# A change to a kernel

A Trainium2 kernel in Tile. Each change is traced through the code before it is run; then its result is given, and at the end why.

## The reference

~~~python
import numpy as np
import jax
import jax.numpy as jnp
def _softmax(x, axis=-1):
    return jax.nn.softmax(x, axis=axis)
def _gelu(x):
    return jax.nn.gelu(x, approximate=True)
def _silu(x):
    return jax.nn.silu(x)
def _sigmoid(x):
    return jax.nn.sigmoid(x)
def _layernorm(x, axis=-1, eps=1e-5):
    m = jnp.mean(x, axis=axis, keepdims=True)
    v = jnp.var(x, axis=axis, keepdims=True)
    return (x - m) / jnp.sqrt(v + eps)
def _scatter_add(tgt, idx, src, axis=0):
    return tgt.at[idx].add(src)
def _segment_sum(src, seg, n):
    return jax.ops.segment_sum(src, seg, n)
kernel_name = 'mk_adj_resnorm_d2_adj_256_a33416'
def setup_inputs(seed: int = 0):
    np.random.seed(seed)
    _w = jnp.asarray
    def _rec_inputs():
        import jax
        import jax.numpy as jnp
        _gk = jax.random.key(seed)
        x = -0.0005207 + 1.001 * jax.random.normal(jax.random.fold_in(_gk, 1), (3327, 256), jnp.float32)
        _a = jax.random.bernoulli(jax.random.fold_in(_gk, 2), 0.00120228, (3327, 3327))
        _af = _a.astype(jnp.float32)
        adj = _af
        return x, adj
    x, adj = _rec_inputs()
    def _L0_gnn_setup():
        import jax, jax.numpy as jnp
        import numpy as np
        NEG_INF = -9000000000000000.0
        ALPHA = 0.2
        key = jax.random.key(seed)
        ks = jax.random.split(key, 8)
        N, F = (8192, 256)
        h = jax.random.normal(ks[0], (N, F), dtype=jnp.float32)
        adj = jax.random.randint(ks[1], (N, N), 0, 2).astype(jnp.float32)
        W = jax.random.normal(ks[2], (F, F), dtype=jnp.float32) * 0.05
        a = jax.random.normal(ks[3], (2 * F, 1), dtype=jnp.float32) * 0.05
        w_ih = jax.random.normal(ks[4], (3 * F, F), dtype=jnp.float32) * 0.05
        w_hh = jax.random.normal(ks[5], (3 * F, F), dtype=jnp.float32) * 0.05
        b_ih = jax.random.normal(ks[6], (3 * F,), dtype=jnp.float32) * 0.05
        b_hh = jax.random.normal(ks[7], (3 * F,), dtype=jnp.float32) * 0.05
        return {'h': h, 'adj': adj, 'W': W, 'a': a, 'w_ih': w_ih, 'w_hh': w_hh, 'b_ih': b_ih, 'b_hh': b_hh}
    _L0_gnn_all = _L0_gnn_setup()
    _L0_gnn_in = {k: v for k, v in _L0_gnn_all.items() if k in ('W', 'a', 'w_ih', 'w_hh', 'b_ih', 'b_hh', )}
    del _L0_gnn_all
    def _L1_gnn_setup():
        import jax, jax.numpy as jnp
        import numpy as np
        D_IN = 256
        D_ATTN = 64
        STEPS = 2
        TOP_P = 0.9
        TAU = 1.0
        LN_EPS = 1e-05
        N_NODES = 8192
        def _top_p_attention(X, W1, W2, W3):
            q = X @ W1.T @ W2.T
            k = X @ W3.T
            logits = q @ k.T / TAU
            probs = jax.nn.softmax(logits, axis=-1)
            idx = jnp.argsort(-probs, axis=-1)
            sp = jnp.take_along_axis(probs, idx, axis=-1)
            cs = jnp.cumsum(sp, axis=-1)
            keep_sorted = cs - sp < TOP_P
            rows = jnp.arange(probs.shape[0])[:, None]
            mask = jnp.zeros(probs.shape, dtype=bool).at[rows, idx].set(keep_sorted)
            A = probs * mask
            return A / jnp.maximum(A.sum(-1, keepdims=True), 1e-12)
        key = jax.random.key(seed)
        ks = jax.random.split(key, 8)
        N, d, da, steps = (N_NODES, D_IN, D_ATTN, STEPS)
        X = jax.random.normal(ks[0], (N, d), dtype=jnp.float32)
        S = jax.random.uniform(ks[1], (N, N), dtype=jnp.float32)
        W1 = jax.random.normal(ks[2], (da, d), dtype=jnp.float32) / np.sqrt(d)
        W2 = jax.random.normal(ks[3], (da, da), dtype=jnp.float32) / np.sqrt(da)
        W3 = jax.random.normal(ks[4], (da, d), dtype=jnp.float32) / np.sqrt(d)
        U1 = jax.random.normal(ks[5], (steps, d, d), dtype=jnp.float32) / np.sqrt(d)
        U2 = jax.random.normal(ks[6], (steps, d, d), dtype=jnp.float32) / np.sqrt(d)
        ln_g = jnp.ones((d,), dtype=jnp.float32)
        ln_b = jnp.zeros((d,), dtype=jnp.float32)
        return {'X': X, 'S': S, 'W1': W1, 'W2': W2, 'W3': W3, 'U1': U1, 'U2': U2, 'ln_g': ln_g, 'ln_b': ln_b}
    _L1_gnn_all = _L1_gnn_setup()
    _L1_gnn_in = {k: v for k, v in _L1_gnn_all.items() if k in ('W1', 'W2', 'W3', 'U1', 'U2', 'ln_g', 'ln_b', )}
    del _L1_gnn_all
    return {
        "x": x,
        "adj": adj,
        "L0_gnn_W": _L0_gnn_in["W"],
        "L0_gnn_a": _L0_gnn_in["a"],
        "L0_gnn_w_ih": _L0_gnn_in["w_ih"],
        "L0_gnn_w_hh": _L0_gnn_in["w_hh"],
        "L0_gnn_b_ih": _L0_gnn_in["b_ih"],
        "L0_gnn_b_hh": _L0_gnn_in["b_hh"],
        "L1_gnn_W1": _L1_gnn_in["W1"],
        "L1_gnn_W2": _L1_gnn_in["W2"],
        "L1_gnn_W3": _L1_gnn_in["W3"],
        "L1_gnn_U1": _L1_gnn_in["U1"],
        "L1_gnn_U2": _L1_gnn_in["U2"],
        "L1_gnn_ln_g": _L1_gnn_in["ln_g"],
        "L1_gnn_ln_b": _L1_gnn_in["ln_b"],
    }
def reference(x, adj, L0_gnn_W, L0_gnn_a, L0_gnn_w_ih, L0_gnn_w_hh, L0_gnn_b_ih, L0_gnn_b_hh, L1_gnn_W1, L1_gnn_W2, L1_gnn_W3, L1_gnn_U1, L1_gnn_U2, L1_gnn_ln_g, L1_gnn_ln_b):
    import jax
    import jax.numpy as jnp
    def _L0_gnn_ref(h, adj, W, a, w_ih, w_hh, b_ih, b_hh):
        import jax, jax.numpy as jnp
        import numpy as np
        NEG_INF = -9000000000000000.0
        ALPHA = 0.2
        F_out = W.shape[1]
        Wh = h @ W
        src = Wh @ a[:F_out]
        dst = Wh @ a[F_out:]
        e = jax.nn.leaky_relu(src + dst.T, ALPHA)
        att = jnp.where(adj > 0, e, NEG_INF)
        att = jax.nn.softmax(att, axis=1)
        h_prime = att @ Wh
        gi = h_prime @ w_ih.T + b_ih
        gh = h @ w_hh.T + b_hh
        i_r, i_z, i_n = jnp.split(gi, 3, axis=1)
        h_r, h_z, h_n = jnp.split(gh, 3, axis=1)
        r = jax.nn.sigmoid(i_r + h_r)
        z = jax.nn.sigmoid(i_z + h_z)
        n = jnp.tanh(i_n + r * h_n)
        return (1.0 - z) * n + z * h
    def _L1_gnn_ref(X, S, W1, W2, W3, U1, U2, ln_g, ln_b):
        import jax, jax.numpy as jnp
        import numpy as np
        D_IN = 256
        D_ATTN = 64
        STEPS = 2
        TOP_P = 0.9
        TAU = 1.0
        LN_EPS = 1e-05
        N_NODES = 8192
        def _top_p_attention(X, W1, W2, W3):
            q = X @ W1.T @ W2.T
            k = X @ W3.T
            logits = q @ k.T / TAU
            probs = jax.nn.softmax(logits, axis=-1)
            idx = jnp.argsort(-probs, axis=-1)
            sp = jnp.take_along_axis(probs, idx, axis=-1)
            cs = jnp.cumsum(sp, axis=-1)
            keep_sorted = cs - sp < TOP_P
            rows = jnp.arange(probs.shape[0])[:, None]
            mask = jnp.zeros(probs.shape, dtype=bool).at[rows, idx].set(keep_sorted)
            A = probs * mask
            return A / jnp.maximum(A.sum(-1, keepdims=True), 1e-12)
        N = X.shape[0]
        R = S + jnp.eye(N, dtype=X.dtype)
        R = R / R.sum(-1, keepdims=True)
        Z = jnp.zeros_like(X)
        Xf = X
        Xa = X
        for n in range(STEPS):
            A = _top_p_attention(Xa, W1, W2, W3)
            Xf = R @ Xf
            Xa = A @ Xa
            Z = Z + Xf @ U1[n].T + Xa @ U2[n].T
        h = X + Z
        mu = h.mean(-1, keepdims=True)
        var = jnp.mean((h - mu) ** 2, axis=-1, keepdims=True)
        return (h - mu) / jnp.sqrt(var + LN_EPS) * ln_g + ln_b
    x = _layernorm(x + _L0_gnn_ref(x, adj, L0_gnn_W, L0_gnn_a, L0_gnn_w_ih, L0_gnn_w_hh, L0_gnn_b_ih, L0_gnn_b_hh), axis=-1)
    x = _layernorm(x + _L1_gnn_ref(x, adj, L1_gnn_W1, L1_gnn_W2, L1_gnn_W3, L1_gnn_U1, L1_gnn_U2, L1_gnn_ln_g, L1_gnn_ln_b), axis=-1)
    return x
~~~

## The kernel

This version passes the check below. Parts that the changes do not touch are left out, as marked.

~~~python
from contextlib import ExitStack
import concourse.bass as bass
import concourse.tile as tile
from concourse import mybir
from concourse.masks import make_identity
from concourse._compat import with_exitstack
F32 = mybir.dt.float32
BF16 = mybir.dt.bfloat16
AF = mybir.ActivationFunctionType
ALU = mybir.AluOpType
AX = mybir.AxisListType
PSUM = bass.MemoryType.PSUM
P = 128
N = 3327
D = 256
DC = D // P
DA = 64
NT = (N + P - 1) // P
TAIL = N - (NT - 1) * P
STEPS = 2
NEG_INF = -9000000000000000.0
# ... lines 22 to 27 stand in the diff
def rows(t):
    return TAIL if t == NT - 1 else P
def cols(t):
    return slice(t * P, t * P + rows(t))
def load_rows(nc, dst, src, cuts):
    for a, b in zip(cuts[:-1], cuts[1:]):
        nc.sync.dma_start(dst[:, a:b, :], src[a * P : b * P, :].rearrange("(t p) d -> p t d", p=P))
    nc.sync.dma_start(dst[:TAIL, NT - 1, :], src[(NT - 1) * P : N, :])
def layer0(tc, ident, x1a, x, adj, W, WT, a, wihT, whhT, b_ih, b_hh):
    nc = tc.nc
    with ExitStack() as ctx:
        keep = ctx.enter_context(tc.tile_pool(name="l0keep", bufs=1))
        xs = keep.tile([P, NT, D], F32, name="xs")
        load_rows(nc, xs, x, (0, 5, 15, NT - 1))
        W_sb = keep.tile([P, DC, D + 1], F32, name="W_sb")
        nc.scalar.dma_start(W_sb[:, :, :D], W.rearrange("(c p) d -> p c d", p=P))
        WT_sb = keep.tile([P, DC, D], F32, name="WT_sb")
        nc.scalar.dma_start(WT_sb, WT.rearrange("(c p) d -> p c d", p=P))
        a_sb = keep.tile([P, 2 * DC], F32, name="a_sb")
        nc.scalar.dma_start(a_sb, a.rearrange("(c p) o -> p (c o)", p=P))
        wih_sb = keep.tile([P, DC, 3 * D], F32, name="wih_sb")
        nc.scalar.dma_start(wih_sb, wihT.rearrange("(c p) d -> p c d", p=P))
        whh_sb = keep.tile([P, DC, 3 * D], F32, name="whh_sb")
        nc.scalar.dma_start(whh_sb, whhT.rearrange("(c p) d -> p c d", p=P))
        bih_sb = keep.tile([P, 3 * D], F32, name="bih_sb")
        nc.scalar.dma_start(bih_sb, b_ih.partition_broadcast(P))
        bhh_sb = keep.tile([P, 3 * D], F32, name="bhh_sb")
        nc.scalar.dma_start(bhh_sb, b_hh.partition_broadcast(P))
        brz_sb = keep.tile([P, 2 * D], F32, name="brz_sb")
        nc.vector.tensor_tensor(brz_sb, bih_sb[:, : 2 * D], bhh_sb[:, : 2 * D], ALU.add)
        xT = keep.tile([P, DC, N], F32, name="xT")
        with ExitStack() as actx:
            att = actx.enter_context(tc.tile_pool(name="att", bufs=1))
            work = actx.enter_context(tc.tile_pool(name="attw", bufs=2))
            pp = actx.enter_context(tc.tile_pool(name="attp", bufs=2, space=PSUM))
            Wh = att.tile([P, NT, D], F32, name="Wh")
            dst_b = att.tile([P, N], F32, name="dst_b")
            src = att.tile([P, NT], F32, name="src")
            ones = att.tile([P, P], F32, name="ones")
            nc.vector.memset(ones, 1.0)
            wdst = att.tile([P, DC, P], F32, name="wdst")
            for c in range(DC):
                pa = pp.tile([P, 512], F32, tag="small", name=f"pa{c}")
# ... lines 71 to 86 left out
                pw = pp.tile([P, 512], F32, tag="small", name=f"pw{t}")
# ... lines 88 to 95 left out
                pd = pp.tile([P, 512], F32, tag="small", name=f"pd{s}")
# ... lines 97 to 101 left out
            for t in range(NT):
# ... lines 103 to 110 left out
                nmax = work.tile([P, 1], F32, tag="nmax", name=f"nmax{t}")
                nc.vector.tensor_reduce(nmax[:r], e[:r], AX.X, ALU.max, negate=True)
                ssum = work.tile([P, 1], F32, tag="ssum", name=f"ssum{t}")
# ... lines 114 to 116 left out
                acc = pp.tile([P, D], F32, tag="acc", name=f"acc{t}")
                product(nc, acc, e, Wh, D, r, ident, pp, work, f"a{t}")
                nc.scalar.activation(x1a[:r, t, :D], acc[:r], AF.Copy, scale=rs[:r])
        with ExitStack() as gctx:
            g1 = gctx.enter_context(tc.tile_pool(name="gru1", bufs=1))
            gw = gctx.enter_context(tc.tile_pool(name="gruw", bufs=3))
# ... lines 123 to 125 left out
            for t in range(NT):
                r = rows(t)
                ph = gp.tile([P, DC, P], F32, tag="ph", name=f"ph{t}")
                for c in range(DC):
                    nc.tensor.transpose(ph[:, c, :r], x1a[:r, t, c * P : (c + 1) * P], ident[:r, :r])
                hT = gw.tile([P, DC, P], F32, tag="hT", name=f"hT{t}")
                nc.scalar.copy(hT[:, :, :r], ph[:, :, :r])
                prz = gp.tile([P, 2 * D], F32, tag="prz", name=f"prz{t}")
                for c in range(DC):
                    nc.tensor.matmul(prz[:r], xT[:, c, cols(t)], whh_sb[:, c, : 2 * D], start=(c == 0), stop=False)
# ... lines 136 to 138 left out
                for c in range(DC):
                    nc.tensor.matmul(
                        pn[:r, 0, :], xT[:, c, cols(t)], whh_sb[:, c, 2 * D :], start=(c == 0), stop=(c == DC - 1)
# ... lines 142 to 147 left out
                nc.vector.tensor_tensor(rz[:r], prz[:r], brz_sb[:r], ALU.add)
                nc.scalar.activation(rz[:r], rz[:r], AF.Sigmoid)
                n = gw.tile([P, D], F32, tag="n", name=f"n{t}")
                nc.vector.tensor_tensor(n[:r], pn[:r, 0, :], bhh_sb[:r, 2 * D :], ALU.add)
                nc.vector.tensor_tensor(n[:r], n[:r], rz[:r, :D], ALU.mult)
                nc.vector.tensor_tensor(n[:r], n[:r], pn[:r, 1, :], ALU.add)
                nc.vector.tensor_tensor(n[:r], n[:r], bih_sb[:r, 2 * D :], ALU.add)
                nc.scalar.activation(n[:r], n[:r], AF.Tanh)
                d = gw.tile([P, D], F32, tag="d", name=f"d{t}")
                nc.gpsimd.tensor_tensor(d[:r], xs[:r, t, :], n[:r], ALU.subtract)
                nc.vector.tensor_tensor(d[:r], d[:r], rz[:r, D:], ALU.mult)
                nc.gpsimd.tensor_tensor(n[:r], n[:r], xs[:r, t, :], ALU.add)
                nc.vector.tensor_tensor(x1a[:r, t, :D], d[:r], n[:r], ALU.add)
                st = gw.tile([P, nc.vector.BN_STATS_DIM], F32, tag="st", name=f"st{t}")
                nc.vector.bn_stats(st[:r], x1a[:r, t, :D])
                nc.vector.bn_aggr(mv[:r, t, :], st[:r])
            sd = g1.tile([P, NT], F32, name="sd")
            nc.vector.tensor_scalar(sd, mv[:, :, 1], LN_EPS, None, ALU.add)
            nc.scalar.activation(sd, sd, AF.Sqrt)
            nc.vector.reciprocal(sd, sd)
            for t in range(NT):
                r = rows(t)
                nc.vector.tensor_scalar(
                    x1a[:r, t, :D], x1a[:r, t, :D], mv[:r, t, 0:1], sd[:r, t : t + 1], ALU.subtract, ALU.mult
                )
def product(nc, acc, A, V, width, r, ident, pp, work, tag):
# ... lines 174 to 180 stand in the diff
        if full:
            nc.scalar.copy(at[:, :full, :r], pt[:, :full, :r])
        if full < n:
            nc.scalar.copy(at[:TAIL, full, :r], pt[:TAIL, full, :r])
        for j in range(g, g + n):
            k = rows(j)
            nc.tensor.matmul(
                acc[:r, :width], at[:k, j - g, :r], V[:k, j, :width], start=(j == 0), stop=(j == NT - 1)
            )
# ... lines 190 to 204 stand in the diff
        nc.scalar.dma_start(self.w3, W3T.rearrange("(c p) d -> p c d", p=P))
        self.w2 = keep.tile([DA, DA], F32, name="w2")
        nc.scalar.dma_start(self.w2, W2T)
        self.u1 = keep.tile([P, STEPS * DC, D], F32, name="u1")
        nc.scalar.dma_start(self.u1, U1T.rearrange("s (c p) d -> p (s c) d", p=P))
        self.u2 = keep.tile([P, STEPS * DC, D], F32, name="u2")
        nc.scalar.dma_start(self.u2, U2T.rearrange("s (c p) d -> p (s c) d", p=P))
        self.g = keep.tile([P, D], F32, name="ln_g")
        nc.scalar.dma_start(self.g, ln_g.partition_broadcast(P))
        self.b = keep.tile([P, D], F32, name="ln_b")
        nc.scalar.dma_start(self.b, ln_b.partition_broadcast(P))
        self.rinv = keep.tile([P, NT], F32, name="rinv")
        self.qT = keep.tile([P, N], F32, name="qT")
        self.kT = keep.tile([P, N], F32, name="kT")
# ... lines 219 to 224 stand in the diff
        pt = self.psm.tile([P, 2 * DC, P], F32, tag="sm", name=f"ptx{tag}")
        for s, a in enumerate(srcs):
            for c in range(DC):
                nc.tensor.transpose(pt[:, s * DC + c, :r], a[:, c * P : (c + 1) * P], self.ident[:r, :r])
        m = len(srcs) * DC
        nc.scalar.copy(xt[:, :m, :r], pt[:, :m, :r])
        return xt
    def qk(self, n, t, src):
        nc, r = self.nc, rows(t)
        at = slice(n * DA, (n + 1) * DA)
        xt = self.transposed([src], r, f"q{n}_{t}")
        p1 = self.psm.tile([P, 512], F32, tag="sm", name=f"p1_{n}_{t}")
        for c in range(DC):
            nc.tensor.matmul(p1[:DA, :r], self.w1[:, c, :], xt[:, c, :r], start=(c == 0), stop=(c == DC - 1))
        t1 = self.work.tile([DA, P], F32, tag="t1", name=f"t1_{n}_{t}")
        nc.scalar.copy(t1[:, :r], p1[:DA, :r])
        pk = self.psm.tile([P, 512], F32, tag="sm", name=f"pk_{n}_{t}")
        for c in range(DC):
            nc.tensor.matmul(pk[at, :r], self.w3[:, c, :], xt[:, c, :r], start=(c == 0), stop=(c == DC - 1))
        nc.scalar.copy(self.kT[at, cols(t)], pk[at, :r])
# ... lines 245 to 277 stand in the diff
            )
            if full < j1:
                nc.sync.dma_start(a[:TAIL, full - j0, :r], self.adjT[full * P : N, cols(t)])
            for j in range(j0, j1):
                k = rows(j)
                nc.tensor.matmul(
                    acc[:r, :width], a[:k, j - j0, :r], V[:k, j, :width], start=False, stop=(j == NT - 1)
                )
        if n == 0:
            nc.vector.reciprocal(self.rinv[:r, t : t + 1], acc[:r, D : D + 1])
            dst = self.xf[:r, t, :]
        else:
            xf2 = self.work.tile([P, D], F32, tag="xf2", name=f"xf2_{t}")
# ... lines 291 to 347 stand in the diff
        nc.vector.bn_stats(st[:r], src)
        mv = self.st.tile([P, 2], F32, tag="mv", name=f"mv{tag}")
        nc.vector.bn_aggr(mv[:r], st[:r])
        sd = self.st.tile([P, 1], F32, tag="sd", name=f"sd{tag}")
        nc.vector.tensor_scalar(sd[:r], mv[:r, 1:2], LN_EPS, None, ALU.add)
# ... lines 353 to 417 stand in the diff
    x, adj, adjT, W, WT, a, wihT, whhT, b_ih, b_hh, W1T, W2T, W3T, U1T, U2T, ln_g, ln_b, out,
):
    const = ctx.enter_context(tc.tile_pool(name="const", bufs=1))
    ident = const.tile([P, P], F32, name="ident")
    make_identity(tc.nc, ident)
    x1a = const.tile([P, NT, D + 1], F32, name="x1a")
    layer0(tc, ident, x1a, x, adj, W, WT, a, wihT, whhT, b_ih, b_hh)
    with ExitStack() as lctx:
        Layer1(tc, lctx, ident, x1a, adjT, W1T, W2T, W3T, U1T, U2T, ln_g, ln_b, out).run()
def kernel(**inputs):
    import numpy as np
    import concourse.bacc as bacc
    from concourse.bass_utils import run_bass_kernel_spmd
    i = {k: np.asarray(v) for k, v in inputs.items()}
    laid = {
        "x": i["x"],
        "adj": i["adj"],
        "adjT": i["adj"].T,
# ... lines 436 to 452 left out
    for name, v in laid.items():
        v = np.ascontiguousarray(v)
        arrays[f"in_{name}_dram"] = v
        args.append(
            nc.dram_tensor(f"in_{name}_dram", v.shape, mybir.dt.from_np(v.dtype), kind="ExternalInput").ap()
        )
    args.append(nc.dram_tensor("out_0_dram", (N, D), F32, kind="ExternalOutput").ap())
# ... lines 460 to 463 left out
~~~

## The check

Each version is built for the chip and then run in the instruction-level simulator with its race detector on. The run must end, and the outputs must be finite and agree with the reference within bounds. A version can fail by a data race, a semaphore race, a deadlock, NaN or inf, wrong values, a read of memory that it has not written, or a refusal by the build. The simulator fills memory that was never written with NaN and refuses most reads of bytes that still belong to an earlier tile. Tile gives a tile its slot at its first write; tiles of one tag take their slots in the order in which the code first writes them, while other ready work may be reordered; a deadlock over slots is found when the kernel is built. The race detector takes semaphore waits and drains, with what follows from them, as order. Queue order serves between TensorE's matmuls and transposes, except in the row-tile case below; on another engine it does not order a compute instruction's write after an earlier compute instruction's read, whatever the distance. It also counts as data races, when nothing orders them, two engines on one PSUM bank and 32-partition quadrant, reads included; two matmuls from different row tiles of one tiling mode into one bank and quadrant; and two Pool instructions in which different Q7 cores both read or both write the same 16 partitions, the cores being counted from each operand's start partition. A wait on an engine's compute instruction covers its earlier compute instructions. Most reads of SBUF or PSUM bytes last written under another tensor's name are refused, padding included.

## Change 1, to the kernel above

~~~diff
--- before.py
+++ after.py
@@ -22,6 +22,13 @@
 ALPHA = 0.2
 TOP_P = 0.9
 LN_EPS = 1e-5
+BIG = 3.0e38
+GROUP = (208, 104)
+LIST = (40, 64)
+DROP = 8
+HARD = 3
+PAY = P + 2 * D + 1
+CUTS = tuple(2.0 ** (8.0 / 2 ** k) for k in range(1, 9))
 LOW = 2.0 ** -16
 EXP_STEPS = (256.0, 16.0, 4.0, 2.0, 2.0)
 MANT_STEPS = tuple(2.0 ** -k for k in range(1, 24))
@@ -174,7 +181,7 @@
     for g in range(0, NT, 4):
         n = min(4, NT - g)
         pt = pp.tile([P, 4, P], F32, tag="tr", name=f"pt{tag}_{g}")
-        at = work.tile([P, 4, P], F32, tag="at", name=f"at{tag}_{g}", bufs=4)
+        at = work.tile([P, 4, P], F32, tag="at", name=f"at{tag}_{g}", bufs=3)
         for j in range(g, g + n):
             nc.tensor.transpose(pt[: rows(j), j - g, :r], A[:r, cols(j)], ident[:r, :r])
         full = n if g + n < NT else n - 1
@@ -190,15 +197,17 @@
 class Layer1:
     def __init__(self, tc, ctx, ident, x1a, adjT, W1T, W2T, W3T, U1T, U2T, ln_g, ln_b, out):
         nc = self.nc = tc.nc
+        self.tc = tc
         self.ident, self.x1a, self.adjT, self.out = ident, x1a, adjT, out
         keep = ctx.enter_context(tc.tile_pool(name="l1keep", bufs=1))
         self.row = ctx.enter_context(tc.tile_pool(name="l1row", bufs=1))
         self.work = ctx.enter_context(tc.tile_pool(name="l1work", bufs=2))
-        self.st = ctx.enter_context(tc.tile_pool(name="l1st", bufs=4))
+        self.st = ctx.enter_context(tc.tile_pool(name="l1st", bufs=2))
         self.plg = ctx.enter_context(tc.tile_pool(name="plg", bufs=2, space=PSUM))
         self.ptr = ctx.enter_context(tc.tile_pool(name="ptr", bufs=2, space=PSUM))
         self.pac = ctx.enter_context(tc.tile_pool(name="pac", bufs=1, space=PSUM))
         self.psm = ctx.enter_context(tc.tile_pool(name="psm", bufs=2, space=PSUM))
+        dram = ctx.enter_context(tc.tile_pool(name="l1dram", bufs=1, space=bass.MemoryType.DRAM))
         self.w1 = keep.tile([P, DC, DA], F32, name="w1")
         nc.scalar.dma_start(self.w1, W1T.rearrange("(c p) d -> p c d", p=P))
         self.w3 = keep.tile([P, DC, DA], F32, name="w3")
@@ -219,6 +228,35 @@
         self.xa = keep.tile([P, NT, D], F32, name="xa")
         self.xf = keep.tile([P, NT, D], F32, name="xf")
         nc.vector.memset(x1a[:, :, D : D + 1], 1.0)
+        self.l = []
+        for k in range(2):
+            l = keep.tile([P, N + DROP], F32, name=f"l{k}")
+            nc.vector.memset(l[:, N:], -BIG)
+            self.l.append(l)
+        self.ones = keep.tile([P, P], F32, name="ones")
+        nc.vector.memset(self.ones, 1.0)
+        ci = self.work.tile([P, P], mybir.dt.int32, tag="xt", name="ci")
+        nc.gpsimd.iota(ci, pattern=[[1, P]], base=0, channel_multiplier=0)
+        col = self.work.tile([P, P], F32, tag="xt", name="colw")
+        nc.vector.tensor_copy(col, ci)
+        self.col = keep.tile([P, DROP], F32, name="col")
+        nc.vector.tensor_copy(self.col, ci[:, :DROP])
+        ri = self.work.tile([P, NT], mybir.dt.int32, tag="xt", name="ri")
+        nc.gpsimd.iota(ri, pattern=[[P, NT]], base=0, channel_multiplier=1)
+        self.rowid = keep.tile([P, NT], F32, name="rowid")
+        nc.vector.tensor_copy(self.rowid, ri)
+        self.lower = keep.tile([P, P], F32, name="lower")
+        nc.vector.tensor_scalar(self.lower, col, self.rowid[:, 0:1], None, ALU.is_gt)
+        self.flag = keep.tile([P, STEPS, NT], F32, name="flag")
+        nc.vector.memset(self.flag, 0.0)
+        self.hflag = keep.tile([P, HARD], F32, name="hflag")
+        nc.vector.memset(self.hflag, 0.0)
+        self.left_over = dram.tile([HARD * P, PAY], F32, name="left_over")
+        z = self.row.tile([P, N], F32, tag="p", name="z", bufs=2)
+        nc.vector.memset(z[:, : PAY - 1], 0.0)
+        nc.vector.memset(z[:, PAY - 1 : PAY], 1.0e6)
+        for k in range(HARD):
+            nc.sync.dma_start(self.left_over[k * P : (k + 1) * P, :], z[:, :PAY])
     def transposed(self, srcs, r, tag):
         nc = self.nc
         xt = self.work.tile([P, 2 * DC, P], F32, tag="xt", name=f"xt{tag}")
@@ -245,33 +283,164 @@
         pq = self.psm.tile([P, 512], F32, tag="sm", name=f"pq_{n}_{t}")
         nc.tensor.matmul(pq[at, :r], self.w2, t1[:, :r], start=True, stop=True)
         nc.scalar.copy(self.qT[at, cols(t)], pq[at, :r])
-    def logits(self, n, t):
-        nc, r = self.nc, rows(t)
+    def logits(self, n, l, q, r, tag):
+        nc = self.nc
         at = slice(n * DA, (n + 1) * DA)
-        p = self.row.tile([P, N], F32, tag="p", name=f"p{n}_{t}", bufs=2)
         for s in range(0, N, 512):
             w = min(512, N - s)
-            pl = self.plg.tile([P, 512], F32, tag="lg", name=f"pl{n}_{t}_{s}")
-            nc.tensor.matmul(pl[:r, :w], self.qT[at, cols(t)], self.kT[at, s : s + w], start=True, stop=True)
-            nc.scalar.copy(p[:r, s : s + w], pl[:r, :w])
-        return p
-    def exps(self, n, t, p):
-        nc, r = self.nc, rows(t)
-        nmax = self.st.tile([P, 1], F32, tag="nmax", name=f"nmax{n}_{t}")
-        nc.vector.tensor_reduce(nmax[:r], p[:r], AX.X, ALU.max, negate=True)
-        ssum = self.st.tile([P, 1], F32, tag="ssum", name=f"ssum{n}_{t}")
-        nc.scalar.activation(p[:r], p[:r], AF.Exp, bias=nmax[:r], accum_out=ssum[:r])
-        thr = self.st.tile([P, 1], F32, tag="thr", name=f"thr{n}_{t}")
+            pl = self.plg.tile([P, 512], F32, tag="lg", name=f"pl{tag}_{s}")
+            nc.tensor.matmul(pl[:r, :w], q, self.kT[at, s : s + w], start=True, stop=True)
+            nc.scalar.copy(l[:r, s : s + w], pl[:r, :w])
+    def q(self, n, t):
+        return self.qT[n * DA : (n + 1) * DA, cols(t)]
+    def small(self, tag, name, w=1, dtype=F32):
+        return self.st.tile([P, w], dtype, tag=tag, name=name)
+    def candidates(self, src, r, group, tag):
+        nc = self.nc
+        groups = -(-N // group)
+        cand = self.work.tile([P, groups * 8], F32, tag="cand", name=f"cand{tag}")
+        for g in range(groups):
+            nc.vector.max(cand[:r, g * 8 : g * 8 + 8], src[:r, g * group : min(N, (g + 1) * group)])
+        last = self.small("last", f"last{tag}")
+        nc.vector.tensor_reduce(
+            last[:r], cand[:r].rearrange("p (g e) -> p g e", e=8)[:, :, 7], AX.X, ALU.max
+        )
+        return cand, last
+    def sort(self, cand, r, length, tag):
+        nc = self.nc
+        lst = self.work.tile([P, length], F32, tag="lst", name=f"lst{tag}")
+        for k in range(0, length, 8):
+            nc.vector.max(lst[:r, k : k + 8], cand[:r])
+            if k + 8 < length:
+                nc.vector.match_replace(cand[:r], lst[:r, k : k + 8], cand[:r], -BIG)
+            yield lst
+    def settle(self, lst, before, last, thr2, r, drop, flag, tag):
+        nc = self.nc
+        length = lst.shape[1]
+        out = self.work.tile([P, length], F32, tag="outl", name=f"out{tag}")
+        nc.vector.tensor_scalar(out[:r], before, thr2[:r], None, ALU.is_ge)
+        kept = self.work.tile([P, length], F32, tag="kept", name=f"kept{tag}")
+        nc.vector.scalar_tensor_tensor(kept[:r], out[:r], BIG, lst[:r], ALU.mult, ALU.max)
+        t = self.small("t", f"t{tag}")
+        nc.vector.tensor_reduce(t[:r], kept[:r], AX.X, ALU.min)
+        d = self.small("d", f"d{tag}")
+        nc.vector.scalar_tensor_tensor(
+            kept[:r], lst[:r], t[:r], out[:r], ALU.is_ge, ALU.mult, accum_out=d[:r]
+        )
+        lim = self.small("lim8", f"lim8{tag}")
+        nc.vector.tensor_tensor(lim[:r], last[:r], lst[:r, length - 1 : length], ALU.max)
+        short = self.small("short", f"short{tag}")
+        nc.vector.tensor_tensor(short[:r], lim[:r], t[:r], ALU.is_ge)
+        if drop is None:
+            nc.vector.tensor_copy(flag, short[:r])
+        else:
+            nc.vector.scalar_tensor_tensor(flag, d[:r], drop + 0.5, short[:r], ALU.is_gt, ALU.max)
+        return t, d
+    def row_sums(self, p, l, nmax, r, tag):
+        nc = self.nc
+        ssum = self.small("ssum", f"ssum{tag}")
+        nc.scalar.activation(p[:r], l[:r, :N], AF.Exp, bias=nmax[:r], accum_out=ssum[:r])
+        return ssum
+    def inverse(self, ssum, sA, r, tag):
+        nc = self.nc
+        rA = self.small("rA", f"rA{tag}")
+        nc.vector.scalar_tensor_tensor(rA[:r], ssum[:r], 1e-12, sA[:r], ALU.mult, ALU.max)
+        nc.vector.reciprocal(rA[:r], rA[:r])
+        return rA
+    def listed(self, n, t):
+        nc, r, tag = self.nc, rows(t), f"{n}_{t}"
+        l = self.l[t % 2]
+        cand, last = self.candidates(l, r, GROUP[n], tag)
+        lists = self.sort(cand, r, LIST[n], tag)
+        lst = next(lists)
+        nmax = self.small("nmax", f"nmax{tag}")
+        nc.vector.tensor_scalar(nmax[:r], lst[:r, 0:1], -1.0, None, ALU.mult)
+        p = self.row.tile([P, N], F32, tag="p", name=f"p{tag}", bufs=2)
+        ssum = self.row_sums(p, l, nmax, r, tag)
+        for lst in lists:
+            pass
+        e = self.work.tile([P, LIST[n]], F32, tag="e", name=f"e{tag}")
+        nc.vector.memset(e[:, 0:1], 0.0)
+        nc.scalar.activation(e[:r, 1:], lst[:r, : LIST[n] - 1], AF.Exp, bias=nmax[:r])
+        return l, p, ssum, lst, last, e
+    def select(self, n, t, l, p, ssum, lst, last, e):
+        nc, r, tag = self.nc, rows(t), f"{n}_{t}"
+        before = self.work.tile([P, LIST[n]], F32, tag="before", name=f"before{tag}")
+        nc.vector.tensor_tensor_scan(before[:r], e[:r], e[:r], 0.0, ALU.add, ALU.add)
+        thr2 = self.small("thr2", f"thr2{tag}")
+        nc.vector.tensor_scalar(thr2[:r], ssum[:r], 2.0 * TOP_P, None, ALU.mult)
+        drop = 0 if n == 0 else DROP
+        thr, d = self.settle(lst, before[:r], last, thr2, r, drop, self.flag[:r, n, t : t + 1], tag)
+        if drop:
+            gone = self.small("gone", f"gone{tag}", DROP)
+            nc.vector.tensor_scalar(gone[:r], self.col[:r, :DROP], d[:r], -2 * BIG, ALU.is_ge, ALU.mult)
+            nc.vector.tensor_scalar(gone[:r], gone[:r], -BIG, thr[:r], ALU.max, ALU.add)
+            rev = l[:r, ::-1]
+            nc.vector.match_replace(rev, gone[:r], rev, -BIG)
+        sA = self.small("sA", f"sA{tag}")
+        nc.vector.scalar_tensor_tensor(p[:r], l[:r, :N], thr[:r], p[:r], ALU.is_ge, ALU.mult, accum_out=sA[:r])
+        return p, self.inverse(ssum, sA, r, tag)
+    def select_by_index(self, p, A, eq, ssum, thr, cur, r, tag):
+        nc = self.nc
+        sgt = self.small("sgt", f"sgt{tag}")
+        nc.vector.scalar_tensor_tensor(A[:r], p[:r], cur[:r], p[:r], ALU.is_gt, ALU.mult, accum_out=sgt[:r])
+        nc.vector.tensor_scalar(eq[:r], p[:r], cur[:r], None, ALU.is_equal)
+        nc.vector.tensor_tensor_scan(p[:r], eq[:r], eq[:r], -2.0, ALU.add, ALU.add)
+        rc = self.small("rc", f"rc{tag}")
+        nc.vector.reciprocal(rc[:r], cur[:r])
+        left = self.small("left", f"left{tag}")
+        nc.vector.tensor_tensor(left[:r], thr[:r], sgt[:r], ALU.subtract)
+        lim = self.small("lim", f"lim{tag}")
+        nc.vector.scalar_tensor_tensor(lim[:r], left[:r], 2.0, rc[:r], ALU.mult, ALU.mult)
+        nc.vector.scalar_tensor_tensor(p[:r], p[:r], lim[:r], eq[:r], ALU.is_lt, ALU.mult)
+        sA = self.small("sA", f"sA{tag}")
+        nc.vector.scalar_tensor_tensor(A[:r], p[:r], cur[:r], A[:r], ALU.mult, ALU.add, accum_out=sA[:r])
+        return self.inverse(ssum, sA, r, tag)
+    def kept_sum(self, p, junk, cand, r, tag):
+        nc = self.nc
+        s = self.small("s", f"s{tag}")
+        nc.vector.scalar_tensor_tensor(junk[:r], p[:r], cand[:r], p[:r], ALU.is_ge, ALU.mult, accum_out=s[:r])
+        return s
+    def exps(self, l, r, tag):
+        nc = self.nc
+        nmax = self.small("nmax", f"nmax{tag}")
+        nc.vector.tensor_reduce(nmax[:r], l[:r, :N], AX.X, ALU.max, negate=True)
+        p = self.row.tile([P, N], F32, tag="p", name=f"p{tag}", bufs=2)
+        ssum = self.row_sums(p, l, nmax, r, tag)
+        thr = self.small("thr", f"thr{tag}")
         nc.vector.tensor_scalar(thr[:r], ssum[:r], TOP_P, None, ALU.mult)
-        return ssum, thr
+        return p, ssum, thr
+    def smallest(self, p, l, thr, r, tag):
+        nc = self.nc
+        cur = self.small("cur", f"cur{tag}")
+        nc.vector.memset(cur, LOW)
+        base = None
+        for i, f in enumerate(EXP_STEPS + MANT_STEPS):
+            if i == len(EXP_STEPS):
+                base = self.st.tile([P, 1], F32, tag="base", name=f"base{tag}", bufs=2)
+                nc.vector.tensor_copy(base[:r], cur[:r])
+            cand = self.small("cnd", f"cnd{tag}_{i}")
+            if base is None:
+                nc.vector.tensor_scalar(cand[:r], cur[:r], f, None, ALU.mult)
+            else:
+                nc.vector.scalar_tensor_tensor(cand[:r], base[:r], f, cur[:r], ALU.mult, ALU.add)
+            s = self.kept_sum(p, l[:, :N], cand, r, f"{tag}_{i}")
+            up = self.small("up", f"up{tag}_{i}")
+            nc.vector.tensor_tensor(up[:r], s[:r], thr[:r], ALU.is_ge)
+            step = self.small("step", f"step{tag}_{i}")
+            nc.vector.tensor_tensor(step[:r], cand[:r], cur[:r], ALU.subtract)
+            nxt = self.small("cur", f"cur{tag}_{i + 1}")
+            nc.vector.scalar_tensor_tensor(nxt[:r], up[:r], step[:r], cur[:r], ALU.mult, ALU.add)
+            cur = nxt
+        return cur
     def propagate(self, n, t):
         nc, r = self.nc, rows(t)
         width = D + 1 if n == 0 else D
         V = self.x1a if n == 0 else self.xf
         acc = self.pac.tile([P, 512], F32, tag="xf", name=f"pxf{n}_{t}")
         nc.tensor.matmul(acc[:r, :width], self.ident[:r, :r], V[:r, t, :width], start=True, stop=False)
-        for j0, j1 in ((0, 7), (7, 14), (14, 20), (20, NT)):
-            a = self.work.tile([P, 7, P], F32, tag="adjT", name=f"adjT{n}_{t}_{j0}", bufs=3)
+        for j0, j1 in ((0, 5), (5, 10), (10, 15), (15, 20), (20, NT)):
+            a = self.work.tile([P, 6, P], F32, tag="adjT", name=f"adjT{n}_{t}_{j0}", bufs=3)
             full = min(j1, NT - 1)
             nc.sync.dma_start(
                 a[:, : full - j0, :r], self.adjT[j0 * P : full * P, cols(t)].rearrange("(j p) i -> p j i", p=P)
@@ -291,57 +460,6 @@
             dst = xf2[:r]
         nc.scalar.activation(dst, acc[:r, :D], AF.Copy, scale=self.rinv[:r, t : t + 1])
         return dst
-    def threshold(self, n, t, p, thr):
-        nc, r = self.nc, rows(t)
-        cur = self.st.tile([P, 1], F32, tag="cur0", name=f"cur{n}_{t}_0", bufs=2)
-        nc.vector.memset(cur, LOW)
-        base = None
-        for i, f in enumerate(EXP_STEPS + MANT_STEPS):
-            if i == len(EXP_STEPS):
-                base = cur
-            cand = self.st.tile([P, 1], F32, tag="cand", name=f"cand{n}_{t}_{i}")
-            if base is None:
-                nc.vector.tensor_scalar(cand[:r], cur[:r], f, None, ALU.mult)
-            else:
-                nc.vector.scalar_tensor_tensor(cand[:r], base[:r], f, cur[:r], ALU.mult, ALU.add)
-            junk = self.row.tile([P, N], BF16, tag="junk", name=f"junk{n}_{t}_{i}")
-            s = self.st.tile([P, 1], F32, tag="s", name=f"s{n}_{t}_{i}")
-            nc.vector.scalar_tensor_tensor(
-                junk[:r], p[:r], cand[:r], p[:r], ALU.is_ge, ALU.mult, accum_out=s[:r]
-            )
-            up = self.st.tile([P, 1], F32, tag="up", name=f"up{n}_{t}_{i}")
-            nc.vector.tensor_tensor(up[:r], s[:r], thr[:r], ALU.is_ge)
-            step = self.st.tile([P, 1], F32, tag="step", name=f"step{n}_{t}_{i}")
-            nc.vector.tensor_tensor(step[:r], cand[:r], cur[:r], ALU.subtract)
-            is_base = i == len(EXP_STEPS) - 1
-            nxt = self.st.tile(
-                [P, 1], F32, tag="base" if is_base else "cur", name=f"cur{n}_{t}_{i + 1}", bufs=2 if is_base else 4
-            )
-            nc.vector.scalar_tensor_tensor(nxt[:r], up[:r], step[:r], cur[:r], ALU.mult, ALU.add)
-            cur = nxt
-            self.cur = cur
-            yield
-    def select(self, n, t, p, ssum, thr):
-        nc, r, cur = self.nc, rows(t), self.cur
-        A = self.row.tile([P, N], F32, tag="A", name=f"A{n}_{t}")
-        sgt = self.st.tile([P, 1], F32, tag="sgt", name=f"sgt{n}_{t}")
-        nc.vector.scalar_tensor_tensor(A[:r], p[:r], cur[:r], p[:r], ALU.is_gt, ALU.mult, accum_out=sgt[:r])
-        eq = self.row.tile([P, N], BF16, tag="junk", name=f"eq{n}_{t}")
-        nc.vector.tensor_scalar(eq[:r], p[:r], cur[:r], None, ALU.is_equal)
-        nc.vector.tensor_tensor_scan(p[:r], eq[:r], eq[:r], -2.0, ALU.add, ALU.add)
-        rc = self.st.tile([P, 1], F32, tag="rc", name=f"rc{n}_{t}")
-        nc.vector.reciprocal(rc[:r], cur[:r])
-        left = self.st.tile([P, 1], F32, tag="left", name=f"left{n}_{t}")
-        nc.vector.tensor_tensor(left[:r], thr[:r], sgt[:r], ALU.subtract)
-        lim = self.st.tile([P, 1], F32, tag="lim", name=f"lim{n}_{t}")
-        nc.vector.scalar_tensor_tensor(lim[:r], left[:r], 2.0, rc[:r], ALU.mult, ALU.mult)
-        nc.vector.scalar_tensor_tensor(p[:r], p[:r], lim[:r], eq[:r], ALU.is_lt, ALU.mult)
-        sA = self.st.tile([P, 1], F32, tag="sA", name=f"sA{n}_{t}")
-        nc.vector.scalar_tensor_tensor(A[:r], p[:r], cur[:r], A[:r], ALU.mult, ALU.add, accum_out=sA[:r])
-        rA = self.st.tile([P, 1], F32, tag="rA", name=f"rA{n}_{t}")
-        nc.vector.scalar_tensor_tensor(rA[:r], ssum[:r], 1e-12, sA[:r], ALU.mult, ALU.max)
-        nc.vector.reciprocal(rA[:r], rA[:r])
-        return A, rA
     def layernorm(self, dst, src, r, tag):
         nc = self.nc
         st = self.st.tile([P, nc.vector.BN_STATS_DIM], F32, tag="bn", name=f"bn{tag}")
@@ -353,65 +471,193 @@
         nc.scalar.activation(sd[:r], sd[:r], AF.Sqrt)
         nc.vector.reciprocal(sd[:r], sd[:r])
         nc.vector.tensor_scalar(dst, src, mv[:r, 0:1], sd[:r], ALU.subtract, ALU.mult)
-    def attended(self, n, t, A, rA):
+    def attended(self, n, A, rA, r, dst, tag):
+        nc = self.nc
+        V = self.x1a if n == 0 else self.xa
+        acc = self.pac.tile([P, 512], F32, tag="av", name=f"pav{tag}")
+        product(nc, acc, A, V, D, r, self.ident, self.ptr, self.work, f"l1_{tag}")
+        nc.scalar.activation(dst, acc[:r, :D], AF.Copy, scale=rA[:r])
+    def payload(self, t, xf2):
         nc, r = self.nc, rows(t)
-        V = self.x1a if n == 0 else self.xa
-        acc = self.pac.tile([P, 512], F32, tag="av", name=f"pav{n}_{t}")
-        product(nc, acc, A, V, D, r, self.ident, self.ptr, self.work, f"l1_{n}_{t}")
-        if n == 0:
-            dst = self.xa[:r, t, :]
-        else:
-            xa2 = self.work.tile([P, D], F32, tag="xa2", name=f"xa2_{t}")
-            dst = xa2[:r]
-        nc.scalar.activation(dst, acc[:r, :D], AF.Copy, scale=rA[:r])
-        return dst
-    def finish(self, t, xf2, xa2):
-        nc, r = self.nc, rows(t)
+        pay = self.work.tile([P, PAY], F32, tag="pay", name=f"pay{t}")
+        pq = self.psm.tile([P, 512], F32, tag="sm", name=f"pqr{t}")
+        nc.tensor.transpose(pq[:r, :P], self.qT[:, cols(t)], self.ident)
+        nc.scalar.copy(pay[:r, :P], pq[:r, :P])
         pz = self.psm.tile([P, 512], F32, tag="sm", name=f"pz{t}")
-        pairs = ((self.xf[:r, t, :], self.xa[:r, t, :]), (xf2, xa2))
-        for s, pair in enumerate(pairs):
+        for s, pair in enumerate(((self.xf[:r, t, :], self.xa[:r, t, :]), (xf2,))):
             xt = self.transposed(pair, r, f"z{s}_{t}")
-            for m, u in enumerate((self.u1, self.u2)):
+            for m in range(len(pair)):
+                u = (self.u1, self.u2)[m]
                 for c in range(DC):
                     nc.tensor.matmul(
                         pz[:r, :D], xt[:, m * DC + c, :r], u[:, s * DC + c, :],
-                        start=(s == m == c == 0), stop=(s == STEPS - 1 and m == 1 and c == DC - 1),
+                        start=(s == m == c == 0), stop=(s == STEPS - 1 and c == DC - 1),
                     )
-        x1 = self.x1a[:r, t, :D]
-        h = self.work.tile([P, D], F32, tag="h", name=f"h{t}")
-        nc.vector.tensor_tensor(h[:r], pz[:r, :D], x1, ALU.add)
-        self.layernorm(h[:r], h[:r], r, f"a{t}")
+        nc.vector.tensor_tensor(pay[:r, P : P + D], pz[:r, :D], self.x1a[:r, t, :D], ALU.add)
+        nc.gpsimd.tensor_copy(pay[:r, P + D : P + 2 * D], self.x1a[:r, t, :D])
+        nc.gpsimd.tensor_copy(pay[:r, PAY - 1 : PAY], self.rowid[:r, t : t + 1])
+        return pay
+    def finish(self, pay, xa2, r, tag):
+        nc = self.nc
+        xt = self.transposed([xa2], r, f"y{tag}")
+        pz = self.psm.tile([P, 512], F32, tag="sm", name=f"py{tag}")
+        for c in range(DC):
+            nc.tensor.matmul(pz[:r, :D], xt[:, c, :r], self.u2[:, DC + c, :], start=(c == 0), stop=(c == DC - 1))
+        h = self.work.tile([P, D], F32, tag="h", name=f"h{tag}")
+        nc.vector.tensor_tensor(h[:r], pz[:r, :D], pay[:r, P : P + D], ALU.add)
+        self.layernorm(h[:r], h[:r], r, f"a{tag}")
         nc.vector.tensor_tensor(h[:r], h[:r], self.g[:r], ALU.mult)
         nc.vector.tensor_tensor(h[:r], h[:r], self.b[:r], ALU.add)
-        nc.vector.tensor_tensor(h[:r], h[:r], x1, ALU.add)
-        o = self.work.tile([P, D], F32, tag="o", name=f"o{t}")
-        self.layernorm(o[:r], h[:r], r, f"b{t}")
-        nc.sync.dma_start(self.out[t * P : t * P + r, :], o[:r])
+        nc.vector.tensor_tensor(h[:r], h[:r], pay[:r, P + D : P + 2 * D], ALU.add)
+        self.layernorm(h[:r], h[:r], r, f"b{tag}")
+        return h
+    def xa2(self, tag):
+        return self.work.tile([P, D], F32, tag="xa2", name=f"xa2_{tag}")
+    def store(self, t, o):
+        r = rows(t)
+        self.nc.sync.dma_start(self.out[t * P : t * P + r, :], o[:r])
+    def put_aside(self, t, pay):
+        nc, r = self.nc, rows(t)
+        flag = self.flag[:, 1, t : t + 1]
+        pos = self.psm.tile([P, 512], F32, tag="sm", name=f"pos{t}")
+        nc.tensor.matmul(pos[:, 0:1], self.lower, flag, start=True, stop=(t == 0))
+        if t:
+            nc.tensor.matmul(pos[:, 0:1], self.ones, self.flagged[:], start=False, stop=True)
+        far = self.small("far", f"far{t}")
+        nc.vector.tensor_scalar(far, flag, -1.0e6, 1.0e6, ALU.mult, ALU.add)
+        idx = self.small("idx", f"idx{t}", dtype=mybir.dt.uint32)
+        nc.vector.tensor_tensor(idx, pos[:, 0:1], far, ALU.add)
+        flagged = self.small("flagged", f"flagged{t}")
+        if t:
+            nc.vector.tensor_tensor(flagged, self.flagged, flag, ALU.add)
+        else:
+            nc.vector.tensor_copy(flagged, flag)
+        self.flagged = flagged
+        nc.gpsimd.indirect_dma_start(
+            out=self.left_over[:, :], out_offset=bass.IndirectOffsetOnAxis(ap=idx[:r, 0:1], axis=0),
+            in_=pay[:r, :], in_offset=None, bounds_check=HARD * P - 1, oob_is_err=False,
+        )
+    def hard(self, k):
+        nc, tag = self.nc, f"h{k}"
+        pay = self.work.tile([P, PAY], F32, tag="pay", name=f"pay{tag}")
+        nc.sync.dma_start(pay, self.left_over[k * P : (k + 1) * P, :])
+        pq = self.psm.tile([P, 512], F32, tag="sm", name=f"pqr{tag}")
+        nc.tensor.transpose(pq[:, :P], pay[:, :P], self.ident)
+        q = self.work.tile([P, P], F32, tag="qh", name=f"q{tag}", bufs=1)
+        nc.scalar.copy(q, pq[:, :P])
+        l = self.l[k % 2]
+        self.logits(1, l, q[DA:, :], P, tag)
+        p, ssum, thr = self.exps(l, P, tag)
+        cand = self.small("cnd", f"cnd{tag}")
+        nc.vector.memset(cand, 2.0 ** -8)
+        for i, f in enumerate(CUTS):
+            s = self.kept_sum(p, l[:, :N], cand, P, f"{tag}_{i}")
+            up = self.small("up", f"up{tag}_{i}")
+            nc.vector.tensor_scalar(up, s, thr, f - 1 / f, ALU.is_ge, ALU.mult)
+            nxt = self.small("cnd", f"cnd{tag}_{i + 1}")
+            nc.vector.scalar_tensor_tensor(nxt, up, 1 / f, cand, ALU.add, ALU.mult)
+            cand = nxt
+        top = self.small("top", f"top{tag}")
+        nc.vector.tensor_scalar(top, cand, CUTS[-1] * 1.0001, None, ALU.mult)
+        below = self.row.tile([P, N], F32, tag="p", name=f"below{tag}", bufs=2)
+        sb = self.small("sb", f"sb{tag}")
+        nc.vector.scalar_tensor_tensor(below, p, top, p, ALU.is_lt, ALU.mult, accum_out=sb)
+        cnd, last = self.candidates(below, P, GROUP[1], tag)
+        for lst in self.sort(cnd, P, LIST[1], tag):
+            pass
+        e = self.work.tile([P, LIST[1]], F32, tag="e", name=f"e{tag}")
+        nc.vector.tensor_tensor(e[:, 0:1], ssum, sb, ALU.subtract)
+        nc.vector.tensor_copy(e[:, 1:], lst[:, : LIST[1] - 1])
+        before = self.work.tile([P, LIST[1]], F32, tag="before", name=f"before{tag}")
+        nc.vector.tensor_tensor_scan(before, e, e, 0.0, ALU.add, ALU.add)
+        thr2 = self.small("thr2", f"thr2{tag}")
+        nc.vector.tensor_scalar(thr2, thr, 2.0, None, ALU.mult)
+        flag = self.small("hf", f"hf{tag}")
+        t, _ = self.settle(lst, before, last, thr2, P, None, flag, tag)
+        late = self.small("late", f"late{tag}")
+        nc.vector.tensor_tensor(late, before[:, 0:1], thr2, ALU.is_ge)
+        nc.vector.tensor_tensor(flag, flag, late, ALU.max)
+        nc.vector.scalar_tensor_tensor(
+            self.hflag[:, k : k + 1], pay[:, PAY - 1 : PAY], N - 0.5, flag, ALU.is_lt, ALU.mult
+        )
+        A = below
+        rA = self.select_by_index(p, A, l[:, :N], ssum, thr, t, P, tag)
+        xa2 = self.xa2(tag)
+        self.attended(1, A, rA, P, xa2, tag)
+        o = self.finish(pay, xa2, P, tag)
+        idx = self.small("idx", f"idx{tag}", dtype=mybir.dt.uint32)
+        nc.vector.tensor_copy(idx, pay[:, PAY - 1 : PAY])
+        nc.gpsimd.indirect_dma_start(
+            out=self.out[:, :], out_offset=bass.IndirectOffsetOnAxis(ap=idx[:, 0:1], axis=0),
+            in_=o[:, :], in_offset=None, bounds_check=N - 1, oob_is_err=False,
+        )
+    def any_of(self, flags, tag):
+        nc = self.nc
+        ps = self.psm.tile([P, 512], F32, tag="sm", name=f"any{tag}")
+        nc.tensor.matmul(ps[0:1, 0:1], flags, self.ones[:, 0:1], start=True, stop=True)
+        num = self.st.tile([1, 1], mybir.dt.int32, tag="num", name=f"num{tag}")
+        nc.vector.tensor_copy(num, ps[0:1, 0:1])
+        return nc.values_load(num[0:1, 0:1], min_val=0, max_val=1 << 24)
+    def again(self, n):
+        nc = self.nc
+        for t in range(NT):
+            r, tag = rows(t), f"s{n}_{t}"
+            if n == 1:
+                pay = self.payload(t, self.propagate(1, t))
+            l = self.l[t % 2]
+            self.logits(n, l, self.q(n, t), r, tag)
+            p, ssum, thr = self.exps(l, r, tag)
+            cur = self.smallest(p, l, thr, r, tag)
+            A = self.row.tile([P, N], F32, tag="p", name=f"A{tag}", bufs=2)
+            rA = self.select_by_index(p, A, l[:, :N], ssum, thr, cur, r, tag)
+            if n == 0:
+                self.attended(n, A, rA, r, self.xa[:r, t, :], tag)
+                self.qk(1, t, self.xa[:r, t, :])
+            else:
+                xa2 = self.xa2(tag)
+                self.attended(n, A, rA, r, xa2[:r], tag)
+                self.store(t, self.finish(pay, xa2[:r], r, tag))
     def run(self):
+        tc, nc = self.tc, self.nc
         for t in range(NT):
             self.qk(0, t, self.x1a[: rows(t), t, :D])
         for n in range(STEPS):
-            p = self.logits(n, 0)
-            ssum, thr = self.exps(n, 0, p)
+            self.logits(n, self.l[0], self.q(n, 0), rows(0), f"{n}_0")
+            state = self.listed(n, 0)
             late = None
             for t in range(NT):
+                r = rows(t)
+                if t + 1 < NT:
+                    self.logits(n, self.l[(t + 1) % 2], self.q(n, t + 1), rows(t + 1), f"{n}_{t + 1}")
+                A, rA = self.select(n, t, *state)
+                if t + 1 < NT:
+                    state = self.listed(n, t + 1)
                 xf = self.propagate(n, t)
-                if t + 1 < NT:
-                    p_next = self.logits(n, t + 1)
-                for i, _ in enumerate(self.threshold(n, t, p, thr)):
-                    if i == 8 and late is not None:
-                        late()
-                    if i == 16 and t + 1 < NT:
-                        next_sums = self.exps(n, t + 1, p_next)
-                A, rA = self.select(n, t, p, ssum, thr)
-                xa = self.attended(n, t, A, rA)
+                if late is not None:
+                    late()
                 if n == 0:
+                    xa = self.xa[:r, t, :]
+                    self.attended(n, A, rA, r, xa, f"{n}_{t}")
                     late = lambda t=t, xa=xa: self.qk(1, t, xa)
                 else:
-                    late = lambda t=t, xf=xf, xa=xa: self.finish(t, xf, xa)
-                if t + 1 < NT:
-                    p, (ssum, thr) = p_next, next_sums
+                    pay = self.payload(t, xf)
+                    self.put_aside(t, pay)
+                    xa2 = self.xa2(t)
+                    self.attended(n, A, rA, r, xa2[:r], f"{n}_{t}")
+                    late = lambda t=t, r=r, pay=pay, xa2=xa2: self.store(t, self.finish(pay, xa2[:r], r, t))
             late()
+            bad = self.small("bad", f"bad{n}")
+            if n == 0:
+                nc.vector.tensor_reduce(bad, self.flag[:, 0, :], AX.X, ALU.add)
+                with tc.If(self.any_of(bad, n) > 0):
+                    self.again(n)
+        for k in range(HARD):
+            self.hard(k)
+        nc.vector.tensor_reduce(bad, self.hflag, AX.X, ALU.add)
+        nc.vector.tensor_scalar(bad, bad, float(HARD * P), None, ALU.mult)
+        nc.vector.tensor_tensor(bad, bad, self.flagged, ALU.add)
+        with tc.If(self.any_of(bad, 1) > HARD * P):
+            self.again(1)
 @with_exitstack
 def tile_kernel(
     ctx: ExitStack, tc: tile.TileContext,
~~~

### Trace

1. Hunks in order.
 - Constants: BIG, GROUP, LIST, DROP, HARD, PAY = 128 + 512 + 1 = 641, CUTS.
 - `product`: tag `at` goes from 4 to 3 slots.
 - `__init__`: pool `l1st` goes to 2 slots. New are a DRAM pool, `self.l` (two rows of N + 8), `ones`, `col`, `rowid`, `lower`, `flag`, `hflag` and `left_over`.
 - `logits` writes into `l`. New or rewritten methods are, among others, `candidates`, `sort`, `settle`, `listed` and `select`. `smallest` and `select_by_index` carry the old search.
 - `propagate`: adjacency chunks of 5 or 6 blocks in a `[P, 6, P]` tile.
 - `attended`, `payload`, `finish`, `put_aside`, `hard`, `any_of`, `again` and `run` are new or rewritten.

2. Sizes: NT = 26 and TAIL = 127. Chunk (20, 26) has 6 blocks with full = 25. It writes blocks 0..4 and then `a[:TAIL, 5, :r]`, which fits the tile.

3. Does SBUF hold it? Bytes per partition, with 32-byte padding.
 - const: 512 + 26752 = 27264.
 - l1keep: w1, w3, w2, u1, u2, g, b give 512+512+256+4096+4096+1024+1024 = 11520. rinv is 128, qT and kT 26624, xa and xf 53248, l 26688. ones, col, rowid, lower, flag, hflag give 512+32+128+512+224+32 = 1440. Total 119648.
 - l1row: `p`, 2 × 13312 = 26624.
 - l1work: xt 4096, t1 1024, adjT 9216, xf2 2048, cand 2048, five list tags 2560, at 6144, pay 5184, h 2048, xa2 2048, qh 512 = 36928.
 - l1st: 34 tags × 2 × 32 = 2176.
 - Sum 212640. The Trainium skill gives about 208 KiB usable. It fits with about 200 bytes over.

4. PSUM: plg 2, ptr 2, pac two tags of 1, psm 2. That is 8 banks of 8.

5. First writes. `l[:, N:]` is memset and columns 0..N-1 come from `logits`. `e[:, 0:1]` is memset and the rest of `e` is the exponential of the list. `flag` is zeroed, so partition 127 of the last tile is defined when `put_aside` reads all of it. `left_over` is filled from `z`, whose 641 columns are both memset ranges. All reads have a writer under their own name.

6. Slots of `p`: `p(t)` is read by `select` and `attended(t)`, and `p(t+1)` is written in `listed(t+1)`. `p(t+2)` first writes after `attended(t)` in code order. Two slots serve. `l` alternates, and `logits(t+1)` goes to the other buffer before `select(t)`.

7. List arithmetic. GROUP 208 gives 16 groups, the last with 207 elements; GROUP 104 gives 32, the last with 103. The lists of 40 and 64 are multiples of 8. The scan adds `e` twice, so `before` is twice the sum of earlier entries, matched by `2.0 * TOP_P`. `before[0]` = 0, so the first entry is always kept and `t` is finite. In `settle`, BIG = 3.0e38 is below the fp32 maximum of about 3.40e38, so `out * BIG` stays finite.

8. `d` counts list entries equal to `t` that are already out, that is, ties to be dropped. At n = 0, `drop` is 0 and the `if drop:` block is skipped. At n = 1, `drop` is 8 and the block runs on every tile.

9. That block:
`nc.vector.tensor_scalar(gone[:r], self.col[:r, :DROP], d[:r], -2 * BIG, ALU.is_ge, ALU.mult)`.
Is the immediate representable? -2 * 3.0e38 = -6.0e38, past the fp32 range. The Trainium skill says that a Vector immediate is fp32 and that the engine computes in fp32. As fp32 this is -inf.
 - Row with d = 0: every column compares 1, and 1 × -inf = -inf is written in all 8 elements. The next line, `-BIG, ALU.max, ALU.add`, brings it to -BIG, and adding `thr` leaves -BIG. It then matches only the eight pads.
 - Row with d = 2: columns 0 and 1 compare 0, and 0 × -inf is NaN. Columns 2..7 are -inf and clamp to -BIG.

10. Does the clamp save the d = 2 row? `max(NaN, -BIG)` either keeps NaN, which then matches no element in `match_replace`, or yields -BIG. Either way `gone` does not hold `thr`, so the tied entries stay in the row and `is_ge thr` keeps too many. Only a finite product, 0 × -6e38 = 0, would give `thr`.

11. Are ties with d > 0 reachable? Step 1's q and k come from `xa`, a top-p average. Rows that keep the same single neighbour receive nearly or exactly equal vectors, hence equal logits. A block of eight drops exists for that case. Even without ties, -inf is written to `gone` at n = 1, t = 0.

12. Remaining places. `put_aside`: `lower[k, i]` is 1 for i > k, so the matmul gives an exclusive prefix. `ones` × `flagged` adds the count of earlier tiles. Unflagged rows get at least 1e6 and are dropped by `bounds_check`. The 127-row tail uses `idx[:r]` and `pay[:r]`, both written.

13. `hard`: padding rows have q = 0, so p = 1, ssum = 3327, top near 1.0001 and t = 1, all finite. Row id 1e6 gives `hflag` 0 and an index outside `out`. If `settle` sets t to BIG, `rc` is about 3.3e-39, products stay finite, and `rA` is floored by `ssum * 1e-12`. `q[DA:, :]` and `kT[64:]` start on the same partition.

14. Order of DRAM writes: `out` rows are written by `store` and by the scatter, and `left_over` by scatters and then read by `hard`. All go through tiles or tensors that Tile tracks, with generated semaphores. `any_of` at the end compares 384 × hard flags plus the flagged count with 384, which triggers correctly.

15. Weighing: space is tight but adds up. The deciding line is the -6e38 immediate, met on the first `select` of step 1. It writes -inf on any data and NaN on tied rows. A refusal of the constant by the build is possible but no printed line shows it; if the special values were tolerated, undropped ties would give wrong values. The forecast is that inf or NaN turns up on the way.

Verdict before the run: it produces NaN or inf (chance of passing: 34 in 100).

### Result

The version produced NaN or inf.

~~~text
NonfiniteError: gone1_0_20770 has 71 nan elements, 6.93359375%
~~~

## Trying a fix

Steps 9 and 10 found this fault. `gone1_0` is the `gone` tile of n = 1, t = 0; its 71 nan elements, 6.93359375% of 128 × 8, are the columns below `d`. The factor must be finite, and `-BIG` already gives the clamp's value.

~~~diff
--- before.py
+++ after.py
@@ -374,5 +374,5 @@
         if drop:
             gone = self.small("gone", f"gone{tag}", DROP)
-            nc.vector.tensor_scalar(gone[:r], self.col[:r, :DROP], d[:r], -2 * BIG, ALU.is_ge, ALU.mult)
+            nc.vector.tensor_scalar(gone[:r], self.col[:r, :DROP], d[:r], -BIG, ALU.is_ge, ALU.mult)
             nc.vector.tensor_scalar(gone[:r], gone[:r], -BIG, thr[:r], ALU.max, ALU.add)
             rev = l[:r, ::-1]
~~~

Columns below `d` become 0 × -3.0e38, a zero, and end as `thr`; the others end as exactly -BIG and match only the eight pads. Shapes, slots and space are unchanged. What remains is what the stop hid, among it the reversed in-place `match_replace`, `payload` and `finish`, the scatters into `left_over` and `out`, the `hard` tiles and the closing `tc.If`. Their printed arithmetic is finite, so a pass is more likely than not. Chance of passing: 77 in 100.

The patched version passed the check.

The run confirms that a finite factor removes the NaN and that nothing behind the first stop fails the check; it was not run on a chip. The patch cures the fault: columns to drop now hold `thr`. It gives up no overlap and no part of the change. The following `ALU.max` with `-BIG` now changes nothing and could go. The printed code shows no second place to mend.

## Why change 1 failed

The deciding rule is from the Trainium skill: a Vector immediate is fp32 and the engine computes in fp32, so a constant past about 3.4e38 becomes infinite and its product with zero is NaN. Before the change nothing here was at risk: `select` broke ties with a scan and `lim`, and had no mask with so large a factor.

A chip would be harmed too, by the fp32 rule (not run): whether `max` keeps NaN or returns -BIG, `gone` never holds `thr` in the columns to drop, so surplus ties stay in `l` and pass `is_ge`.

The trace in hindsight. The verdict before the run was right. Steps 9 and 10 decided it, and both hold.

The result settles two doubts: step 11's question whether rows with `d` above zero occur (71 positions in the first tile of n = 1), and step 15's possible build refusal, since the simulator ran. Step 11's reason for the ties, rows sharing one neighbour, is a guess that no run shows. Step 10's two outcomes of `max` on NaN were left open, and the message does not choose between them. Step 14's claim that Tile orders the DRAM writes is not proven by a test of its own, but the patched version keeps that code and passes with the race detector on.

To carry over. When a change builds a mask by multiplying a 0/1 compare with a huge constant, evaluate the constant in fp32: a multiple of a near-limit value can overflow to infinity, and the zero case of that product is then NaN, which a later clamp at the large bound does not turn back into zero.
